# A change to a kernel

A Trainium2 kernel in raw Bass. Each change is traced through the code before it is run; then its result is given, and at the end why.

## The inputs

From the reference program:

~~~python
kernel_name = 'mk_macaron_d1_jaxref_r8_1b28fb'
~~~

The reference program's inputs, by name, type and shape:

~~~text
L0_attn_x: float32 [4, 512, 128]
L0_attn_in_proj_w: float32 [772, 128]
L0_attn_conv_w: float32 [512, 4]
L0_attn_conv_b: float32 [512]
L0_attn_dt_bias: float32 [4]
L0_attn_A_log: float32 [4]
L0_attn_D: float32 [4]
L0_attn_norm_w: float32 [256]
L0_attn_out_proj_w: float32 [128, 256]
L0_attn_ln_w: float32 [128]
L0_attn_ln_b: float32 [128]
L0_ffn_Wr: float32 [128, 8]
L0_ffn_br: float32 [8]
L0_ffn_W1: float32 [8, 128, 512]
L0_ffn_b1: float32 [8, 512]
L0_ffn_W2: float32 [8, 512, 128]
L0_ffn_b2: float32 [8, 128]
~~~

## The kernel

This version passes the check below. Parts that the changes do not touch are left out, as marked.

~~~python
import concourse.bass as bass
# ... lines 2 to 7 stand in the diff
ALU = mybir.AluOpType
ACT = mybir.ActivationFunctionType
AX = mybir.AxisListType
ds = bass.ds
P = 128
BATCH, SEQ, D = 4, 512, 128
TOK = BATCH * SEQ
NT = TOK // P
NC = SEQ // P
NE, HID, KTOP = 8, 512, 2
HC = HID // P
# ... lines 19 to 35 stand in the diff
    def __init__(self, engine, sem):
        self.engine, self.sem, self.base, self.n, self.fixed = engine, sem, 0, 0, 0
    def done(self, instruction):
        instruction.then_inc(self.sem, 1)
        self.n += 1
    def settle(self):
        self.engine.wait_ge(self.sem, self.base + self.n)
    def link(self, instruction):
        self.done(instruction)
        self.settle()
    def enter(self, i, per):
        self.fixed = self.base + self.n
        self.base, self.n, self.per = self.fixed + i * per, 0, per
    def leave(self, count):
# ... lines 50 to 78 stand in the diff
                  ln_w, ln_b, Wr, br, W1, b1, W2, b2, out):
    ctx = ExitStack()
    with ctx:
        def sb(name, shape, dt=F32):
            return ctx.enter_context(nc.sbuf_tensor(name, shape, dt))
        def sem(name):
            return ctx.enter_context(nc.semaphore(name))
        X = sb("X", [P, NT, D])
# ... lines 87 to 94 stand in the diff
        in_rows = sb("in_rows", [P, 6, D])
        in_rows_dt = sb("in_rows_dt", [HEADS, D])
        WT = sb("WT", [P, WCOLS])
# ... lines 98 to 105 left out
        nw = sb("nw", [P, IC])
        diagD = sb("diagD", [P, IC, P])
        lnw = sb("lnw", [P, D])
        lnb = sb("lnb", [P, D])
        ident = sb("ident", [P, P])
# ... lines 111 to 126 stand in the diff
        rt = sb("rt", [P, NT])
        shift = sb("shift", [P, NT])
        rv = sb("rv", [P, NT])
        lg = sb("lg", [P, NT, NE])
        top = sb("top", [P, NT, 8])
        topi = sb("topi", [P, NT, 8], U32)
        topf = sb("topf", [P, NT, KTOP])
        gate = sb("gate", [P, KTOP, NT])
# ... lines 135 to 173 stand in the diff
        dt = sb("dt", [P, NT, HEADS])
# ... lines 175 to 182 stand in the diff
        btok = [sb(f"btok{u}", [P, STATE]) for u in range(2)]
        gm = [sb(f"gm{u}", [P, P]) for u in range(2)]
        seg_rhs = [sb(f"seg_rhs{u}", [P, HEADS, P]) for u in range(2)]
# ... lines 186 to 188 left out
        S = sb("S", [P, INNER])
# ... lines 190 to 192 left out
        y2T = sb("y2T", [P, NC, IC, P])
        sq = [sb(f"sq{u}", [P, IC, P]) for u in range(2)]
        O = sb("O", [P, NT, D + 1])
# ... lines 196 to 202 stand in the diff
        s_w = sem("s_w")
        s_const = sem("s_const")
        s_iota = sem("s_iota")
        s_prep = sem("s_prep")
        s_w1s = sem("s_w1s")
        s_pool = sem("s_pool")
# ... lines 209 to 215 stand in the diff
        s_added = sem("s_added")
        s_rs = sem("s_rs")
# ... lines 218 to 222 left out
        s_gd = sem("s_gd")
        s_ge = sem("s_ge")
# ... lines 225 to 245 stand in the diff
        s_comb_pool = sem("s_comb_pool")
        s_out = sem("s_out")
# ... lines 248 to 277 left out
        s_oc = sem("s_oc")
        s_lnb = sem("s_lnb")
# ... lines 280 to 290 stand in the diff
            else:
                engine.wait_ge(s_xn[0], NC * ((BATCH - 1) * n + max(g, 1)))
        @block.sync
        def _(sp_):
            for g in range(BATCH):
                sp_.dma_start(X[:, g * NC:(g + 1) * NC, :], xf[:, g * NC:(g + 1) * NC, :]).then_inc(s_x[g], 16)
            sp_.dma_start(WrS[:], Wr).then_inc(s_wr, 16)
            sp_.dma_start(BrS[:], br.partition_broadcast(P)).then_inc(s_wr, 16)
            params = [
                (vec_rows[0:NE * HC, :], b1.rearrange("e (c p) -> (e c) p", p=P)),
                (in_rows[:, 0:2, :], in_proj_w[0:INNER, :].rearrange("(c p) d -> p c d", p=P)),
                (in_rows[:, 2:6, :], in_proj_w[INNER:INNER + CONV, :].rearrange("(c p) d -> p c d", p=P)),
                (in_rows_dt[:], in_proj_w[INNER + CONV:INNER + CONV + HEADS, :]),
# ... lines 304 to 310 stand in the diff
            params += [(Dch[k * HD:(k + 1) * HD, c:c + 1], D_skip[2 * c + k:2 * c + k + 1].partition_broadcast(HD))
                       for c in range(IC) for k in range(2)]
            assert len(params) == N_PARAMS
            for dst, src in params:
# ... lines 315 to 332 stand in the diff
            for g in range(BATCH):
                if g < BATCH - 1:
                    sp_.wait_ge(s_comb, 2 + g + 1)
                else:
                    sp_.wait_ge(s_comb_pool, 2)
                sp_.dma_start(of[:, g * NC:(g + 1) * NC, :], X[:, g * NC:(g + 1) * NC, :]).then_inc(s_out, 16)
            sp_.wait_ge(s_out, 16 * BATCH)
# ... lines 340 to 345 left out
        def _(pool):
            g = nc.gpsimd
            st = Steps(pool, s_pool)
            st.done(g.memset(ident[:], 0.0))
# ... lines 350 to 356 stand in the diff
                            pattern=[[-1, P]], channel_multiplier=1).then_inc(s_const, 1)
            g.affine_select(out=upto[:], in_=upto[:], compare_op=ALU.is_ge, fill=0.0, base=0,
# ... lines 359 to 398 stand in the diff
                pool.wait_ge(s_gated, 2 * layer + 2)
                g.tensor_tensor(xb, xb, Y2[:, NT - NC:NT, :], ALU.add).then_inc(s_comb_pool, 1)
            def mixer():
                def segments(q, u):
                    if beyond(q, 2):
                        pool.wait_ge(s_seg, q - 1)
                    g.tensor_tensor(seg_rhs[u][:], upto[:].unsqueeze(1).broadcast_to([P, HEADS, P]),
                                    row(la, q).unsqueeze(2).broadcast_to([P, HEADS, P]), ALU.mult).then_inc(s_segr, 1)
                def mixing(q, u):
# ... lines 408 to 411 left out
                    g.tensor_tensor(mix[u][:], eseg[u][:], gm[u][:].unsqueeze(1).broadcast_to([P, HEADS, P]),
                                    ALU.mult).then_inc(s_mix, 1)
                def squares(q, u):
                    pool.wait_ge(s_sq, q + 1)
                    g.tensor_tensor(sq[u][:, 0, :], sq[u][:, 0, :], sq[u][:, 1, :], ALU.add).then_inc(s_sqs, 1)
# ... lines 417 to 452 left out
        def _(pe):
            mm = nc.tensor.matmul
            def keep_busy(n):
                for _ in range(n):
                    mm(PS[0][:, 0:P], ident[:], ones[:], start=True, stop=True)
            def norm_project(n, rhs, width, besides=None):
                def small(g):
                    bank = PS[1 if g == BATCH - 1 and not besides else 2]
                    pe.wait_ge(s_xnt, BATCH * n + g + 1)
                    for t in range(g * NC, (g + 1) * NC):
                        last = mm(bank[:, t * width:(t + 1) * width], XNT[:, t * P:(t + 1) * P], rhs,
# ... lines 464 to 469 left out
                for groups in ((0, 1), (2, 3)) if besides else ((0, 1), (2,), (3,)):
                    for k in groups:
                        wait_xn(pe, n, k)
                        for c in range(NC):
                            last = nc.tensor.transpose(PS[3 + k][:, c * P:(c + 1) * P], XN[:, k * NC + c, :], ident[:])
                        last.then_inc(s_lnT, 1)
# ... lines 476 to 481 left out
            def weights():
                pe.wait_ge(s_par, PARAMS)
# ... lines 484 to 488 left out
                nc.tensor.transpose(PS[7][:, 260:260 + VECS], vec_rows[:], ident[0:VECS, 0:VECS])
                for c in range(IC):
                    last = nc.tensor.transpose(PS[5][:, c * P:(c + 1) * P], out_rows[:, c * P:(c + 1) * P], ident[:])
# ... lines 492 to 543 stand in the diff
                    if m == 0 and not beyond(n, 1):
                        pe.wait_ge(s_xnt, BATCH + 1)
                    if m >= 2:
                        pe.wait_ge(s_cv, n * TAPS + (m - 1))
# ... lines 548 to 558 left out
                def batch(b, last_batch=False):
# ... lines 560 to 585 left out
                    def s2(c):
# ... lines 587 to 596 left out
                        for h in range(HEADS):
                            last = mm(PS[6][:, h * HD:(h + 1) * HD], mix[u][:, h, :], xdt[u][:, h * HD:(h + 1) * HD],
                                      start=False, stop=True, skip_group_check=True)
                        if c:
                            pe.wait_ge(s_S, b * (NC - 1) + c)
                            last = mm(PS[6][:, INNER:2 * INNER], conv[3][:, tile], S[:], start=True, stop=True,
# ... lines 603 to 624 left out
                    if first:
                        pe.wait_ge(s_la, 1)
                        flat = la[:].rearrange("p t h -> p (t h)")
                        for k, m in enumerate((upto, after, ones)):
                            last = mm(PS[3][:, k * NT * HEADS:(k + 1) * NT * HEADS], m[:], flat, start=True, stop=True)
# ... lines 630 to 683 left out
        def _(act):
            A = nc.scalar.activation
            st = Steps(act, s_act)
            def norm(n, g):
# ... lines 688 to 690 left out
                for t in range(g * NC, (g + 1) * NC):
                    A(XN[:, t, :], X[:, t, :], ACT.Identity, bias=shift[:, t:t + 1],
                      scale=rs[:, t:t + 1]).then_inc(s_xn[1], 1)
            def norm_project(n, besides=None):
                norm(n, 1)
                for g in range(BATCH):
                    act.wait_ge(s_lnT, BATCH * n + g + 1)
                    A(XNT[:, g * SEQ:(g + 1) * SEQ], PS[3 + g][:], ACT.Copy).then_inc(s_xnt, 1)
# ... lines 699 to 701 left out
            def weights():
                act.wait_ge(s_prep, 1)
                act.wait_ge(s_par, PARAMS)
                st.done(A(WT[:, Z0:Z0 + INNER], PS[6][:, 0:INNER], ACT.Copy))
                st.done(A(WT[:, X0:X0 + INNER], PS[6][:, INNER:2 * INNER], ACT.Copy))
                st.done(A(WT[:, X0 + INNER:X0 + CONV], PS[7][:, 0:2 * P], ACT.Copy))
# ... lines 708 to 714 stand in the diff
                st.settle()
                A(WoT[:, 1, :], PS[5][:, P:2 * P], ACT.Copy, scale=nw[:, 1:2]).then_inc(s_w1s, 1)
# ... lines 717 to 749 stand in the diff
                        last = A(Y[:, t, :], Y[:, t, :], ACT.Copy, scale=gate[:, k, t:t + 1])
                        if t < NT - 1:
                            st.done(last)
                    last.then_inc(s_gated, 1)
            def mixer():
                def tap(n, m):
# ... lines 756 to 759 left out
                    A(acc[m][:], PS[m % 2][:], ACT.Identity, bias=cb[:, k:k + 1],
                      scale=cw[:, k, TAPS - 1:TAPS]).then_inc(s_tap, 1)
                def silu(n, m):
                    if m < TAPS:
                        act.wait_ge(s_cv, n * TAPS + (m + 1))
                        if beyond(n, 1):
                            act.wait_ge(s_yp, n * NC)
                        A(conv[BLOCKS[m]][:], acc[m][:], ACT.Silu).then_inc(s_silu, 1)
# ... lines 768 to 775 left out
                def copy_out(q):
                    act.wait_ge(s_o, q + 1)
                    A(row(O, q), PS[4][:, 0:D + 1], ACT.Copy).then_inc(s_oc, 1)
# ... lines 779 to 845 left out
            for t in range(2 * NC):
                last = A(fin[:, t, :], fin[:, t, :], ACT.Copy, scale=rs[:, t:t + 1])
# ... lines 848 to 854 left out
        def _(dve):
# ... lines 856 to 860 left out
                def link(instruction):
                    nonlocal k
                    st.done(instruction)
                    if besides:
                        besides(k)
                        k += 1
                    st.settle()
# ... lines 868 to 897 left out
            def parameters():
                dve.wait_ge(s_par, PARAMS)
                dve.wait_ge(s_w1s, 1)
# ... lines 901 to 903 left out
            def route(layer):
                for part, (lo, hi) in enumerate(((0, EARLIER), (EARLIER, NT))):
                    dve.wait_ge(s_small, 3 * layer + part + 1)
# ... lines 907 to 912 left out
                    for t in range(lo, hi):
                        st.done(v.max_index(topi[:, t, :], top[:, t, :], lg[:, t, :]))
                v.tensor_tensor(gd[:], top[:, :, 1], top[:, :, 0], ALU.subtract).then_inc(s_gd, 1)
# ... lines 916 to 1006 stand in the diff
                for t in range(g * NC, (g + 1) * NC):
                    last = add_choice(1, Y2, t)
                last.then_inc(s_comb, 1)
# ... lines 1010 to 1012 left out
            def first_choice(layer, g):
                dve.wait_ge(s_yl[g], 32 * (layer + 1))
# ... lines 1015 to 1017 left out
                def link(instruction):
                    st.done(instruction)
                    besides()
                    st.settle()
# ... lines 1022 to 1268 left out
~~~

## The check

Each version is built for the chip and then run in the instruction-level simulator with its race detector on. The run must end, and the outputs must be finite and agree with the reference within bounds. A version can fail by a data race, a semaphore race, a deadlock, NaN or inf, wrong values, a read of memory that it has not written, or a refusal by the build. The simulator fills memory that was never written with NaN and refuses most reads of bytes that still belong to an earlier tile.

## Change 1, to the kernel above

~~~diff
--- before.py
+++ after.py
@@ -2,6 +2,7 @@
 from concourse import mybir
 from contextlib import ExitStack
 F32 = mybir.dt.float32
+F16 = mybir.dt.float16
 BF16 = mybir.dt.bfloat16
 I32 = mybir.dt.int32
 U32 = mybir.dt.uint32
@@ -19,17 +20,20 @@
 NG = KTOP * NT
 SLOT_TILES = NG + NE - 1
 TRIO = 3
-LAP = 2 * TRIO
-TURNS = SLOT_TILES // LAP
-assert LAP > SLOT_TILES - TURNS * LAP > 0
+SLOTS = KTOP * TOK
+DENSE = SLOTS // P
+XG_RING, YS_RING = 8, 12
 W1W = HID + HC
+W2W = HC * D + 1
 INNER, STATE, HEADS, HD, TAPS = 256, 128, 4, 64, 4
 CONV = INNER + 2 * STATE
 IC = INNER // P
-VECS = NE * HC + CONV // P + IC
+VECS = NE * HC + CONV // P + IC + NE
 EPS = 1e-5
 LEAST_DECAY = -100.0
 RSQRT_SEED = float(0x5F3759DF)
+ROUND_TO_P = 1.5 * 2.0 ** 30
+MID_PAIR = SLOTS // 2
 Z0, DT0, X0 = 0, INNER, INNER + HEADS
 WCOLS = 2 * INNER + 2 * STATE + HEADS
 class Steps:
@@ -50,29 +54,19 @@
         assert self.n == self.per, (self.n, self.per)
         self.base, self.n = self.fixed + count * self.per, 0
 BLOCKS = (2, 3, 0, 1, 4, 5)
-def early(turn, u):
-    return isinstance(turn, int) and turn * LAP + u < TRIO
 def beyond(i, n):
     return not (isinstance(i, int) and i < n)
-def in_steps(engine, ahead):
-    def step(turn, u):
-        for k in sorted(ahead, reverse=True):
-            t, w = turn + (u + k) // LAP, (u + k) % LAP
-            if not (isinstance(t, int) and t * LAP + w >= SLOT_TILES):
-                ahead[k](t, w)
-    for early_step in range(-max(ahead), 0):
-        for k in sorted(ahead, reverse=True):
-            if early_step + k >= 0:
-                ahead[k](0, early_step + k)
-    for u in range(LAP):
-        step(0, u)
-    with engine.Fori(1, TURNS) as turn:
-        for u in range(LAP):
-            step(turn, u)
-    for u in range(SLOT_TILES - TURNS * LAP):
-        step(TURNS, u)
-def tiles_of(u):
-    return len(range(u, SLOT_TILES, LAP))
+ARRIVALS = [(t,) for t in range(6)] + [(t, t + 1) for t in range(6, DENSE, 2)]
+ARRIVAL_STEP = [t - 2 for t in range(6)] + [4, 5] + [(4 * p + 1) // 3 for p in range(5, DENSE // 2)]
+GROUP_OF = [g for g, tiles in enumerate(ARRIVALS) for _ in tiles]
+LEAVES = [(t, t + 1) for t in range(0, DENSE - 2, 2)] + [(DENSE - 2,), (DENSE - 1,)]
+LEAVE_STEP = [tiles[-1] + NE for tiles in LEAVES[:-2]] + [SLOT_TILES - 1, SLOT_TILES]
+def arrivals_at(step):
+    return [g for g, at in enumerate(ARRIVAL_STEP) if at == step]
+def leaves_at(step):
+    return [m for m, at in enumerate(LEAVE_STEP) if at == step]
+def ring_uses(u, ring):
+    return len(range(u, DENSE, ring))
 def row(tensor, t):
     return tensor[:, ds(t, 1), :].rearrange("p a c -> p (a c)")
 def macaron_block(nc, x, in_proj_w, conv_w, conv_b, dt_bias, A_log, D_skip, norm_w, out_proj_w,
@@ -87,8 +81,7 @@
         XN = sb("XN", [P, NT, D])
         XNT = sb("XNT", [P, TOK])
         W1S = sb("W1S", [P, NE, W1W])
-        W2S = sb("W2S", [P, NE, HC, D])
-        B2S = sb("B2S", [P, NE, D])
+        W2S = sb("W2S", [P, NE, W2W])
         vec_rows = sb("vec_rows", [VECS, P])
         WrS = sb("WrS", [P, NE])
         BrS = sb("BrS", [P, NE])
@@ -111,16 +104,14 @@
         ones = sb("ones", [P, P])
         upto = sb("upto", [P, P])
         after = sb("after", [P, P])
-        before_bf = sb("before_bf", [P, P], BF16)
+        not_before_bf = sb("not_before_bf", [P, P], BF16)
         ones_bf = sb("ones_bf", [P, P], BF16)
         iota_e = sb("iota_e", [P, NE])
         iota_t = sb("iota_t", [P, NT])
         iota_st = sb("iota_st", [P, SLOT_TILES])
-        iota_p = sb("iota_p", [P, 1])
-        iota_b = sb("iota_b", [P, P, NG], BF16)
-        iota_a = sb("iota_a", [P, SLOT_TILES, NG], BF16)
-        no_pair = sb("no_pair", [P, SLOT_TILES])
-        group_row = sb("group_row", [P, NG], BF16)
+        iota_n = sb("iota_n", [P, P], F16)
+        iota_a = sb("iota_a", [P, DENSE, NG], F16)
+        pair = sb("pair", [P, NG])
         stats = sb("stats", [P, NT, 6])
         mv = sb("mv", [P, NT, 2])
         rs = sb("rs", [P, NT])
@@ -135,39 +126,37 @@
         gd = sb("gd", [P, NT])
         ge = sb("ge", [P, NT])
         gr = sb("gr", [P, NT])
-        pick = sb("pick", [P, KTOP, NT, NE])
-        picks_bf = sb("picks_bf", [P, NT * NE], BF16)
-        cnt = sb("cnt", [P, NE, NT])
+        pick = sb("pick", [P, KTOP, NE, NT])
+        picks_bf = sb("picks_bf", [P, NE * NT], BF16)
         run = sb("run", [P, NE, NT])
-        excl = sb("excl", [P, NE, NT])
         n_e = sb("n_e", [P, NE])
         cmp16 = sb("cmp16", [P, NE, NT])
         tiles_e = sb("tiles_e", [P, NE])
         end_e = sb("end_e", [P, NE])
-        adj = sb("adj", [P, NE])
-        base = sb("base", [P, NE, NT])
-        slot_all = sb("slot_all", [P, NT, NE])
-        slot_pick = sb("slot_pick", [P, KTOP, NT, NE])
-        slot = sb("slot", [P, NG])
-        slot_i = sb("slot_i", [P, NG], I32)
-        a_i = sb("a_i", [P, NG], I32)
-        b_i = sb("b_i", [P, NG], I32)
-        a_bf = sb("a_bf", [P, NG], BF16)
-        b_bf = sb("b_bf", [P, NG], BF16)
-        rhs_ids = sb("rhs_ids", [P, 3, SLOT_TILES, NG], BF16)
-        onehot_b = sb("onehot_b", [P, P, NG], BF16)
-        ids_f = sb("ids_f", [P, SLOT_TILES])
-        rows_out = sb("rows_out", [P, SLOT_TILES], I32)
-        rows_in = sb("rows_in", [P, SLOT_TILES], I32)
+        short_e = sb("short_e", [P, NE])
+        slot_all = sb("slot_all", [P, NE, NT])
+        slot_pick = sb("slot_pick", [P, KTOP, NE, NT])
+        slot = sb("slot", [P, KTOP, NT])
+        slot_r = sb("slot_r", [P, NG])
+        a_f = sb("a_f", [P, NG], F16)
+        b_f = sb("b_f", [P, NG])
+        onehot_a = sb("onehot_a", [P, DENSE, NG], F16)
+        onehot_b = sb("onehot_b", [P, NG, P], F16)
+        rows_out = sb("rows_out", [P, DENSE], I32)
+        rows_in = sb("rows_in", [P, DENSE], I32)
         te_cmp = sb("te_cmp", [P, SLOT_TILES, NE])
         te_f = sb("te_f", [P, SLOT_TILES])
         te_i = sb("te_i", [P, SLOT_TILES], I32)
-        XG = [sb(f"XG{u}", [P, D]) for u in range(LAP)]
-        XT = [sb(f"XT{u}", [P, P]) for u in range(TRIO)]
+        start_f = sb("start_f", [P, SLOT_TILES])
+        start_i = sb("start_i", [P, SLOT_TILES], I32)
+        XG = sb("XG", [P, XG_RING, D])
+        XT_all = sb("XT_all", [P, SLOTS + P])
         W1B = [sb(f"W1B{u}", [P, W1W]) for u in range(TRIO)]
+        W2B = [sb(f"W2B{u}", [P, W2W]) for u in range(TRIO)]
         H = [sb(f"H{u}", [P, HC, P]) for u in range(TRIO)]
-        YS = [sb(f"YS{u}", [P, D]) for u in range(LAP)]
-        Y12 = sb("Y12", [P, KTOP, NT, D])
+        YT_all = sb("YT_all", [P, SLOTS + P])
+        YS = sb("YS", [P, YS_RING, D])
+        Y12 = YT_all[:, 0:SLOTS].rearrange("p (k t d) -> p k t d", k=KTOP, t=NT)
         Y1, Y2 = Y12[:, 0, :, :], Y12[:, 1, :, :]
         dtr = sb("dtr", [P, NT, HEADS])
         sp = [sb(f"sp{k}", [P, NT, HEADS]) for k in range(5)]
@@ -175,8 +164,8 @@
         la = sb("la", [P, NT, HEADS])
         decay = sb("decay", [P, 3, NT, HEADS])
         dtd = sb("dtd", [P, NT, HEADS])
-        acc = [sb(f"acc{k}", [P, SEQ]) for k in range(TAPS)]
-        conv = [sb(f"conv{k}", [P, SEQ]) for k in range(TAPS)]
+        acc = [XT_all[:, k * SEQ:(k + 1) * SEQ] for k in range(TAPS)]
+        conv = [XT_all[:, (TAPS + k) * SEQ:(TAPS + k + 1) * SEQ] for k in range(TAPS)]
         gz = Y12
         xdt = [sb(f"xdt{u}", [P, INNER]) for u in range(2)]
         xend = [sb(f"xend{u}", [P, INNER]) for u in range(2)]
@@ -196,7 +185,7 @@
         res, fin = Y1, Y2
         PS = [ctx.enter_context(nc.psum_tensor(f"PS{i}", [P, 512], F32)) for i in range(8)]
         xn_dram = nc.dram_tensor("xn_rows", [TOK, D], F32, kind="Internal").ap()
-        y_dram = nc.dram_tensor("y_rows", [KTOP * TOK + SLOT_TILES * P, D], F32, kind="Internal").ap()
+        y_dram = nc.dram_tensor("y_rows", [SLOTS, D], F32, kind="Internal").ap()
         s_x = [sem(f"s_x{g}") for g in range(BATCH)]
         s_wr = sem("s_wr")
         s_par = sem("s_par")
@@ -209,7 +198,6 @@
         s_side = sem("s_side")
         s_dve = sem("s_dve")
         s_act = sem("s_act")
-        s_ids_p = sem("s_ids_p")
         s_near = sem("s_near")
         s_weighed = sem("s_weighed")
         s_scaled = sem("s_scaled")
@@ -225,21 +213,25 @@
         s_picks = sem("s_picks")
         s_cnt = sem("s_cnt")
         s_ob = sem("s_ob")
-        s_ids = sem("s_ids")
+        s_oa = sem("s_oa")
         s_idp = sem("s_idp")
         s_te = sem("s_te")
         s_rows = sem("s_rows")
-        s_gath = [sem(f"s_gath{u}") for u in range(LAP)]
-        s_sc = [sem(f"s_sc{u}") for u in range(LAP)]
+        s_start = sem("s_start")
+        s_gath = [sem(f"s_gath{u}") for u in range(XG_RING)]
+        s_sc = [sem(f"s_sc{u}") for u in range(YS_RING)]
         s_xt = sem("s_xt")
         s_xtc = sem("s_xtc")
         s_w1 = sem("s_w1")
+        s_w2 = [sem(f"s_w2_{u}") for u in range(TRIO)]
         s_upa = sem("s_upa")
         s_upb = sem("s_upb")
         s_ra = sem("s_ra")
         s_rb = sem("s_rb")
         s_y = sem("s_y")
-        s_yc = sem("s_yc")
+        s_ytw = sem("s_ytw")
+        s_yo = sem("s_yo")
+        s_ysc = sem("s_ysc")
         s_yl = [sem(f"s_yl{g}") for g in range(BATCH)]
         s_gated = sem("s_gated")
         s_comb = sem("s_comb")
@@ -280,11 +272,10 @@
         block = ctx.enter_context(nc.Block())
         xf = x.rearrange("b s d -> (b s) d").rearrange("(t p) d -> p t d", p=P)
         of = out.rearrange("b s d -> (b s) d").rearrange("(t p) d -> p t d", p=P)
-        N_CONST = 10
-        QUARTER = NG // 4
+        N_CONST = 9
         EARLIER = NT - NC
-        N_PARAMS = 12 + 2 * IC
-        WR, PARAMS, WEIGHTS = 16 * 2, 16 * N_PARAMS, 16 * 3
+        N_PARAMS = 13 + 2 * IC
+        WR, PARAMS, WEIGHTS = 16 * 2, 16 * N_PARAMS, 16 * (1 + NE)
         def wait_xn(engine, n, g):
             if g == 1:
                 engine.wait_ge(s_xn[1], NC * (n + 1))
@@ -304,7 +295,8 @@
                 (out_rows[:], out_proj_w),
                 (cw[:], conv_w.rearrange("(c p) k -> p c k", p=P)),
                 (vec_rows[NE * HC:NE * HC + TAPS, :], conv_b.rearrange("(c p) -> c p", p=P)),
-                (vec_rows[NE * HC + TAPS:VECS, :], norm_w.rearrange("(c p) -> c p", p=P)),
+                (vec_rows[NE * HC + TAPS:NE * HC + TAPS + IC, :], norm_w.rearrange("(c p) -> c p", p=P)),
+                (vec_rows[NE * HC + TAPS + IC:VECS, :], b2),
                 (dtb[:], dt_bias.partition_broadcast(P)), (alog[:], A_log.partition_broadcast(P)),
                 (lnw[:], ln_w.partition_broadcast(P)), (lnb[:], ln_b.partition_broadcast(P)),
             ]
@@ -315,18 +307,27 @@
                 sp_.dma_start(dst, src).then_inc(s_par, 16)
             for dst, src in (
                 (W1S[:, :, 0:HID], W1.rearrange("e d h -> d e h")),
-                (W2S[:].rearrange("p e c d -> p (e c) d"), W2.rearrange("e (c p) d -> p (e c) d", p=P)),
-                (B2S[:], b2.partition_broadcast(P)),
+                *((W2S[:, e, 0:HC * D].rearrange("p (c d) -> p c d", c=HC), W2[e].rearrange("(c p) d -> p c d", p=P))
+                  for e in range(NE)),
             ):
                 sp_.dma_start(dst, src).then_inc(s_w, 16)
             xn_v = xn_dram.rearrange("(t p) d -> p t d", p=P)
-            y_v = y_dram[0:KTOP * TOK, :].rearrange("(k t p) d -> k p t d", p=P, k=KTOP)
+            y_v = y_dram.rearrange("(k t p) d -> k p t d", p=P, k=KTOP)
             for layer in range(2):
                 for g in range(BATCH):
                     wait_xn(sp_, 2 * layer, g)
                     sp_.dma_start(xn_v[:, g * NC:(g + 1) * NC, :], XN[:, g * NC:(g + 1) * NC, :]).then_inc(s_xnd, 16)
-                for u in range(LAP):
-                    sp_.wait_ge(s_sc[u], 16 * tiles_of(u) * (layer + 1))
+                sp_.wait_ge(s_te, layer + 1)
+                sp_.wait_ge(s_w1s, 1)
+                sp_.wait_ge(s_w, WEIGHTS)
+                for j in range(SLOT_TILES):
+                    w = j % TRIO
+                    e = sp_.value_load(te_i[0:1, j:j + 1], min_val=0, max_val=NE - 1)
+                    if layer * SLOT_TILES + j >= TRIO:
+                        sp_.wait_ge(s_ytw, layer * SLOT_TILES + j - TRIO + 1)
+                    sp_.dma_start(W2B[w][:], W2S[:, ds(e, 1), :].rearrange("p a d -> p (a d)")).then_inc(s_w2[w], 16)
+                for u in range(YS_RING):
+                    sp_.wait_ge(s_sc[u], 16 * ring_uses(u, YS_RING) * (layer + 1))
                 for g in (0, BATCH - 1, *range(1, BATCH - 1)):
                     for k, Y in enumerate((Y1, Y2)):
                         sp_.dma_start(Y[:, g * NC:(g + 1) * NC, :], y_v[k, :, g * NC:(g + 1) * NC, :]).then_inc(s_yl[g], 16)
@@ -350,7 +351,8 @@
             st.done(g.memset(ones[:], 1.0))
             st.done(g.memset(upto[:], 1.0))
             st.done(g.memset(after[:], 1.0))
-            st.done(g.memset(before_bf[:], 1.0))
+            st.done(g.memset(not_before_bf[:], -1.0))
+            st.done(g.memset(XT_all[:, SLOTS:SLOTS + P], 0.0))
             st.done(g.memset(ones_bf[:], 1.0))
             st.settle()
             g.affine_select(out=ident[:], in_=ident[:], compare_op=ALU.not_equal, fill=1.0, base=0,
@@ -359,40 +361,32 @@
                             pattern=[[1, P]], channel_multiplier=-1).then_inc(s_const, 1)
             g.affine_select(out=after[:], in_=after[:], compare_op=ALU.is_gt, fill=0.0, base=0,
                             pattern=[[-1, P]], channel_multiplier=1).then_inc(s_const, 1)
-            g.affine_select(out=before_bf[:], in_=before_bf[:], compare_op=ALU.is_gt, fill=0.0, base=0,
-                            pattern=[[1, P]], channel_multiplier=-1).then_inc(s_const, 1)
+            g.affine_select(out=not_before_bf[:], in_=not_before_bf[:], compare_op=ALU.is_ge, fill=0.0, base=0,
+                            pattern=[[-1, P]], channel_multiplier=1).then_inc(s_const, 1)
             small = dict(allow_small_or_imprecise_dtypes=True)
             g.iota(iota_e[:], pattern=[[1, NE]], base=0, channel_multiplier=0, **small).then_inc(s_const, 1)
             g.iota(iota_t[:], pattern=[[P, NT]], base=0, channel_multiplier=0, **small).then_inc(s_const, 1)
             g.iota(iota_st[:], pattern=[[1, SLOT_TILES]], base=0, channel_multiplier=0, **small).then_inc(s_const, 1)
-            g.iota(iota_p[:], pattern=[[0, 1]], base=0, channel_multiplier=1, **small).then_inc(s_const, 1)
-            g.iota(no_pair[:], pattern=[[-P, SLOT_TILES]], base=-KTOP * TOK, channel_multiplier=-1, **small).then_inc(s_const, 1)
-            g.iota(group_row[:], pattern=[[P, NG]], base=0, channel_multiplier=0, **small).then_inc(s_const, 1)
-            g.iota(iota_a[:], pattern=[[1, SLOT_TILES], [0, NG]], base=0, channel_multiplier=0, **small).then_inc(s_iota, 1)
-            g.iota(iota_b[:], pattern=[[1, P], [0, NG]], base=0, channel_multiplier=0, **small).then_inc(s_iota, 1)
+            g.iota(iota_n[:], pattern=[[-1, P]], base=0, channel_multiplier=0, **small).then_inc(s_const, 1)
+            g.iota(pair[:], pattern=[[P, NG]], base=-MID_PAIR, channel_multiplier=1, **small).then_inc(s_const, 1)
+            g.iota(iota_a[:], pattern=[[1, DENSE], [0, NG]], base=0, channel_multiplier=0, **small).then_inc(s_iota, 1)
             def experts(layer):
                 pool.wait_ge(s_xnd, 16 * BATCH * (layer + 1))
                 pool.wait_ge(s_rows, layer + 1)
-                def gather(j):
-                    u = j % LAP
-                    if j >= LAP:
-                        pool.wait_ge(s_xt, layer * SLOT_TILES + j - LAP + 1)
-                    g.indirect_dma_start(out=XG[u][:], out_offset=None, in_=xn_dram,
-                                         in_offset=bass.IndirectOffsetOnAxis(ap=rows_in[:, j:j + 1], axis=0)
+                for i in range(DENSE):
+                    u = i % XG_RING
+                    if i >= XG_RING:
+                        pool.wait_ge(s_xt, layer * len(ARRIVALS) + GROUP_OF[i - XG_RING] + 1)
+                    g.indirect_dma_start(out=XG[:, u, :], out_offset=None, in_=xn_dram,
+                                         in_offset=bass.IndirectOffsetOnAxis(ap=rows_in[:, i:i + 1], axis=0)
                                          ).then_inc(s_gath[u], 16)
-                def scatter(j):
-                    u = j % LAP
-                    pool.wait_ge(s_yc, layer * SLOT_TILES + j + 1)
-                    g.indirect_dma_start(out=y_dram, in_=YS[u][:], in_offset=None,
-                                         out_offset=bass.IndirectOffsetOnAxis(ap=rows_out[:, j:j + 1], axis=0)
-                                         ).then_inc(s_sc[u], 16)
-                ahead = LAP + 2
-                for j in range(ahead):
-                    gather(j)
-                for j in range(SLOT_TILES):
-                    if j + ahead < SLOT_TILES:
-                        gather(j + ahead)
-                    scatter(j)
+                for m, tiles in enumerate(LEAVES):
+                    pool.wait_ge(s_ysc, layer * len(LEAVES) + m + 1)
+                    for i in tiles:
+                        u = i % YS_RING
+                        g.indirect_dma_start(out=y_dram, in_=YS[:, u, :], in_offset=None,
+                                             out_offset=bass.IndirectOffsetOnAxis(ap=rows_out[:, i:i + 1], axis=0)
+                                             ).then_inc(s_sc[u], 16)
                 xb = X[:, NT - NC:NT, :]
                 pool.wait_ge(s_gated, 2 * layer + 1)
                 st.link(g.tensor_tensor(xb, xb, Y1[:, NT - NC:NT, :], ALU.add))
@@ -492,52 +486,74 @@
                 last.then_inc(s_prep, 1)
             def experts(layer):
                 pe.wait_ge(s_picks, layer + 1)
-                mm(PS[3][:, 0:NT * NE], before_bf[:], picks_bf[:], start=True, stop=True)
-                mm(PS[4][:, 0:NT * NE], ones_bf[:], picks_bf[:], start=True, stop=True).then_inc(s_cnt, 1)
-                keep_busy(22)
+                mm(PS[4][:, 0:NE * NT], ones_bf[:], picks_bf[:], start=True, stop=True)
+                mm(PS[3][:, 0:NE * NT], not_before_bf[:], picks_bf[:], start=True, stop=True).then_inc(s_cnt, 1)
+                keep_busy(12)
                 pe.wait_ge(s_w1s, 1)
-                pe.wait_ge(s_ids, 2 * (layer + 1))
-                pe.wait_ge(s_ids_p, layer + 1)
+                pe.wait_ge(s_oa, layer + 1)
                 for q in range(NG):
-                    if q % QUARTER == 0:
-                        pe.wait_ge(s_ob, 4 * layer + q // QUARTER + 1)
-                    last = mm(PS[5][:, 0:3 * SLOT_TILES], onehot_b[:, :, q], rhs_ids[:, :, :, q],
+                    pe.wait_ge(s_ob, NG * layer + q + 1)
+                    last = mm(PS[5][:, 0:DENSE], onehot_b[:, q, :], onehot_a[:, :, q],
                               start=(q == 0), stop=(q == NG - 1))
                 last.then_inc(s_idp, 1)
-                keep_busy(10)
-                pe.wait_ge(s_te, layer + 1)
-                B0 = layer * SLOT_TILES
+                keep_busy(14)
+                pe.wait_ge(s_start, layer + 1)
                 pe.wait_ge(s_w, WEIGHTS)
-                def turned(turn, u):
-                    j = turn * LAP + u
-                    pe.wait_ge(s_gath[u], 16 * (layer * tiles_of(u) + turn + 1))
-                    if not (early(turn, u) and u == 0):
-                        pe.wait_ge(s_xtc, B0 + j)
-                    nc.tensor.transpose(PS[0][:, 0:P], XG[u][:], ident[:]).then_inc(s_xt, 1)
-                def up(turn, u):
-                    j = turn * LAP + u
-                    w = u % TRIO
-                    pe.wait_ge(s_xtc, B0 + j + 1)
+                B0, G0, L0 = layer * SLOT_TILES, layer * len(ARRIVALS), layer * len(LEAVES)
+                def arrive(g):
+                    if G0 + g >= 2:
+                        pe.wait_ge(s_xtc, G0 + g - 1)
+                    for k, i in enumerate(ARRIVALS[g]):
+                        u = i % XG_RING
+                        pe.wait_ge(s_gath[u], 16 * (layer * ring_uses(u, XG_RING) + i // XG_RING + 1))
+                        last = nc.tensor.transpose(PS[0][:, (2 * (g % 2) + k) * P:(2 * (g % 2) + k + 1) * P],
+                                                   XG[:, u, :], ident[:])
+                    last.then_inc(s_xt, 1)
+                def up(j):
+                    w = j % TRIO
+                    start = pe.value_load(start_i[0:1, j:j + 1], min_val=0, max_val=SLOTS)
+                    pe.wait_ge(s_xtc, G0 + GROUP_OF[min(j, DENSE - 1)] + 1)
                     pe.wait_ge(s_w1, B0 + j + 1)
+                    if B0 + j >= 2:
+                        pe.wait_ge(s_ra, B0 + j - 1)
+                        pe.wait_ge(s_rb, B0 + j - 1)
                     for half, ready in enumerate((s_upa, s_upb)):
                         for c in range(2):
                             h = 2 * half + c
-                            last = mm(PS[2 + TRIO * half + w][:, c * P:(c + 1) * P], W1B[w][:, h * P:(h + 1) * P],
-                                      XT[w][:], start=True, stop=True)
+                            last = mm(PS[2 + 2 * half + j % 2][:, c * P:(c + 1) * P], W1B[w][:, h * P:(h + 1) * P],
+                                      XT_all[:, ds(start, P)], start=True, stop=True)
                         last.then_inc(ready, 1)
-                def down(turn, u):
-                    j = turn * LAP + u
-                    w = u % TRIO
-                    e = pe.value_load(te_i[0:1, ds(j, 1)], min_val=0, max_val=NE - 1)
+                def down(j):
+                    w = j % TRIO
+                    pe.wait_ge(s_w2[w], 16 * (layer * SLOT_TILES // TRIO + j // TRIO + 1))
                     pe.wait_ge(s_ra, B0 + j + 1)
                     pe.wait_ge(s_rb, B0 + j + 1)
-                    if not (early(turn, u) and u == 0):
-                        pe.wait_ge(s_yc, B0 + j)
+                    if B0 + j >= 2:
+                        pe.wait_ge(s_ytw, B0 + j - 1)
                     for c in range(HC):
-                        last = mm(PS[1][:, 0:D], H[w][:, c, :], W2S[:, ds(e, 1), c, :].rearrange("p a d -> p (a d)"),
+                        last = mm(PS[1 + 6 * (j % 2)][:, 0:P], W2B[w][:, c * D:(c + 1) * D], H[w][:, c, :],
                                   start=(c == 0), stop=(c == HC - 1))
                     last.then_inc(s_y, 1)
-                in_steps(pe, {2: turned, 1: up, 0: down})
+                def leave(m):
+                    pe.wait_ge(s_ytw, B0 + min(LEAVES[m][-1] + NE, SLOT_TILES))
+                    if L0 + m >= 2:
+                        pe.wait_ge(s_ysc, L0 + m - 1)
+                    for k, i in enumerate(LEAVES[m]):
+                        last = nc.tensor.transpose(PS[6][:, (2 * (m % 2) + k) * P:(2 * (m % 2) + k + 1) * P],
+                                                   YT_all[:, i * P:(i + 1) * P], ident[:])
+                    last.then_inc(s_yo, 1)
+                for step in range(-2, SLOT_TILES):
+                    if 0 <= step + 1 < SLOT_TILES:
+                        up(step + 1)
+                    for g in arrivals_at(step):
+                        arrive(g)
+                    if step < SLOT_TILES - 1:
+                        for m in leaves_at(step):
+                            leave(m)
+                    if step >= 0:
+                        down(step)
+                for m in leaves_at(SLOT_TILES - 1) + leaves_at(SLOT_TILES):
+                    leave(m)
             def mixer():
                 def project(n, m):
                     k = BLOCKS[m]
@@ -708,7 +724,8 @@
                 st.done(A(WT[:, DT0:DT0 + HEADS], PS[7][:, 256:256 + HEADS], ACT.Copy))
                 st.done(A(W1S[:, :, HID:W1W], PS[7][:, 260:260 + NE * HC].rearrange("p (e c) -> p e c", e=NE), ACT.Copy))
                 st.done(A(cb[:], PS[7][:, 260 + NE * HC:260 + NE * HC + TAPS], ACT.Copy))
-                st.done(A(nw[:], PS[7][:, 260 + NE * HC + TAPS:260 + VECS], ACT.Copy))
+                st.done(A(nw[:], PS[7][:, 260 + NE * HC + TAPS:260 + NE * HC + TAPS + IC], ACT.Copy))
+                st.done(A(W2S[:, :, HC * D:W2W], PS[7][:, 260 + NE * HC + TAPS + IC:260 + VECS].unsqueeze(2), ACT.Copy))
                 st.done(A(expA[:], alog[:], ACT.Exp))
                 st.settle()
                 st.done(A(WoT[:, 0, :], PS[5][:, 0:P], ACT.Copy, scale=nw[:, 0:1]))
@@ -717,33 +734,50 @@
             def experts(layer):
                 act.wait_ge(s_gd, layer + 1)
                 A(ge[:], gd[:], ACT.Exp).then_inc(s_ge, 1)
-                act.wait_ge(s_ids, 2 * layer + 1)
-                A(rhs_ids[:, 2, :, :], rhs_ids[:, 0, :, :], ACT.Copy, scale=iota_p[:, 0:1]).then_inc(s_ids_p, 1)
                 act.wait_ge(s_te, layer + 1)
                 act.wait_ge(s_w1s, 1)
-                B0 = layer * SLOT_TILES
+                B0, L0 = layer * SLOT_TILES, layer * len(LEAVES)
                 act.wait_ge(s_w, WEIGHTS)
-                def weights_of(turn, u):
-                    j = turn * LAP + u
-                    w = u % TRIO
-                    e = act.value_load(te_i[0:1, ds(j, 1)], min_val=0, max_val=NE - 1)
-                    if not early(turn, u):
+                def weights_of(j):
+                    w = j % TRIO
+                    e = act.value_load(te_i[0:1, j:j + 1], min_val=0, max_val=NE - 1)
+                    if B0 + j >= TRIO:
                         act.wait_ge(s_upb, B0 + j - TRIO + 1)
                         act.wait_ge(s_ra, B0 + j - TRIO + 1)
                         act.wait_ge(s_rb, B0 + j - TRIO + 1)
                     A(W1B[w][:], W1S[:, ds(e, 1), :].rearrange("p a h -> p (a h)"), ACT.Copy).then_inc(s_w1, 1)
-                def relu(turn, u):
-                    j = turn * LAP + u
-                    w = u % TRIO
+                def relu(j):
+                    w = j % TRIO
                     act.wait_ge(s_upb, B0 + j + 1)
                     act.wait_ge(s_w1, B0 + j + 1)
-                    if not early(turn, u):
+                    if B0 + j >= TRIO:
                         act.wait_ge(s_y, B0 + j - TRIO + 1)
                     for c in range(2):
-                        last = A(H[w][:, 2 + c, :], PS[2 + TRIO + w][:, c * P:(c + 1) * P], ACT.Relu,
+                        last = A(H[w][:, 2 + c, :], PS[4 + j % 2][:, c * P:(c + 1) * P], ACT.Relu,
                                  bias=W1B[w][:, HID + 2 + c:HID + 3 + c])
                     last.then_inc(s_rb, 1)
-                in_steps(act, {2: weights_of, 1: relu})
+                def copy_out(m):
+                    act.wait_ge(s_yo, L0 + m + 1)
+                    tiles = LEAVES[m]
+                    for i in tiles:
+                        u = i % YS_RING
+                        if layer * DENSE + i >= YS_RING:
+                            act.wait_ge(s_sc[u], 16 * (layer * ring_uses(u, YS_RING) + i // YS_RING))
+                    u, n = tiles[0] % YS_RING, len(tiles)
+                    A(YS[:, u:u + n, :].rearrange("p t d -> p (t d)"), PS[6][:, 2 * (m % 2) * P:(2 * (m % 2) + n) * P],
+                      ACT.Copy).then_inc(s_ysc, 1)
+                for j in range(TRIO):
+                    weights_of(j)
+                for step in range(-1, SLOT_TILES):
+                    if step + 1 < SLOT_TILES:
+                        relu(step + 1)
+                    if TRIO <= step + 3 < SLOT_TILES:
+                        weights_of(step + 3)
+                    if step < SLOT_TILES - 1:
+                        for m in leaves_at(step):
+                            copy_out(m)
+                for m in leaves_at(SLOT_TILES - 1) + leaves_at(SLOT_TILES):
+                    copy_out(m)
                 act.wait_ge(s_yl[BATCH - 1], 32 * (layer + 1))
                 for k, Y in enumerate((Y1, Y2)):
                     for t in range(NT - NC, NT):
@@ -916,91 +950,89 @@
                 st.settle()
                 st.link(v.tensor_copy(topf[:], topi[:, :, 0:KTOP]))
                 for k in range(KTOP):
-                    st.done(v.tensor_tensor(pick[:, k, :, :], iota_e[:].unsqueeze(1).broadcast_to([P, NT, NE]),
-                                            topf[:, :, k:k + 1].broadcast_to([P, NT, NE]), ALU.is_equal))
+                    st.done(v.tensor_tensor(pick[:, k, :, :], iota_e[:].unsqueeze(2).broadcast_to([P, NE, NT]),
+                                            topf[:, :, k].unsqueeze(1).broadcast_to([P, NE, NT]), ALU.is_equal))
                 st.settle()
-                v.tensor_tensor(picks_bf[:].rearrange("p (t e) -> p t e", e=NE), pick[:, 0, :, :], pick[:, 1, :, :],
+                v.tensor_tensor(picks_bf[:].rearrange("p (e t) -> p e t", e=NE), pick[:, 0, :, :], pick[:, 1, :, :],
                                 ALU.add).then_inc(s_picks, 1)
                 dve.wait_ge(s_cnt, layer + 1)
-                st.link(v.tensor_copy(cnt[:], PS[4][:, 0:NT * NE].rearrange("p (t e) -> p e t", e=NE)))
-                st.link(v.tensor_tensor_scan(run[:].rearrange("p e t -> p (e t)"), ones[:, 0:NT * NE],
-                                             cnt[:].rearrange("p e t -> p (e t)"), 0.0, ALU.mult, ALU.add))
-                st.link(v.tensor_tensor(excl[:], run[:], cnt[:], ALU.subtract))
-                st.link(v.tensor_tensor(n_e[:], run[:, :, NT - 1], excl[:, :, 0], ALU.subtract))
-                st.link(v.tensor_tensor(cmp16[:], n_e[:].unsqueeze(2).broadcast_to([P, NE, NT]),
-                                        iota_t[:].unsqueeze(1).broadcast_to([P, NE, NT]), ALU.is_gt))
-                st.link(v.tensor_reduce(tiles_e[:], cmp16[:], AX.X, ALU.add))
-                st.link(v.tensor_tensor_scan(end_e[:], ones[:, 0:NE], tiles_e[:], 0.0, ALU.mult, ALU.add))
-                st.link(v.tensor_tensor(adj[:], end_e[:], tiles_e[:], ALU.subtract))
-                st.link(v.scalar_tensor_tensor(out=adj[:], in0=adj[:], scalar=float(P), in1=excl[:, :, 0],
-                                               op0=ALU.mult, op1=ALU.subtract))
-                st.link(v.tensor_tensor(base[:], excl[:], adj[:].unsqueeze(2).broadcast_to([P, NE, NT]), ALU.add))
-                st.link(v.tensor_tensor(slot_all[:], PS[3][:, 0:NT * NE].rearrange("p (t e) -> p t e", e=NE),
-                                        base[:].rearrange("p e t -> p t e"), ALU.add))
+                st.link(v.tensor_tensor_scan(run[:].rearrange("p e t -> p (e t)"), ones[:, 0:NE * NT],
+                                             PS[4][:, 0:NE * NT], 0.0, ALU.mult, ALU.add))
+                st.link(v.tensor_tensor(slot_all[:], PS[3][:, 0:NE * NT].rearrange("p (e t) -> p e t", e=NE), run[:],
+                                        ALU.add))
                 for k in range(KTOP):
                     st.done(v.tensor_tensor(slot_pick[:, k, :, :], pick[:, k, :, :], slot_all[:], ALU.mult))
                 st.settle()
-                st.link(v.tensor_reduce(slot[:], slot_pick[:].rearrange("p k t e -> p (k t) e"), AX.X, ALU.add))
-                st.link(v.tensor_copy(slot_i[:], slot[:]))
-                st.done(v.tensor_scalar(a_i[:], slot_i[:], 7, None, ALU.logical_shift_right))
-                st.done(v.tensor_scalar(b_i[:], slot_i[:], P - 1, None, ALU.bitwise_and))
-                st.settle()
-                st.done(v.tensor_copy(a_bf[:], a_i[:]))
-                st.link(v.tensor_copy(b_bf[:], b_i[:]))
-                dve.wait_ge(s_iota, 2)
-                v.tensor_tensor(rhs_ids[:, 0, :, :], iota_a[:], a_bf[:].unsqueeze(1).broadcast_to([P, SLOT_TILES, NG]),
-                                ALU.is_equal).then_inc(s_ids, 1)
-                dve.wait_ge(s_ids, 2 * layer + 1)
-                v.tensor_tensor(rhs_ids[:, 1, :, :], rhs_ids[:, 0, :, :],
-                                group_row[:].unsqueeze(1).broadcast_to([P, SLOT_TILES, NG]), ALU.mult).then_inc(s_ids, 1)
-                for k in range(4):
-                    part = slice(k * QUARTER, (k + 1) * QUARTER)
-                    v.tensor_tensor(onehot_b[:, :, part], iota_b[:, :, part],
-                                    b_bf[:, part].unsqueeze(1).broadcast_to([P, P, QUARTER]),
-                                    ALU.is_equal).then_inc(s_ob, 1)
+                st.link(v.tensor_reduce(slot[:], slot_pick[:].rearrange("p k e t -> p k t e"), AX.X, ALU.add))
+                slots = slot[:].rearrange("p k t -> p (k t)")
+                st.link(v.tensor_scalar(slot_r[:], slots, -(P - 1) / 2, ROUND_TO_P, ALU.add, ALU.add))
+                st.done(v.tensor_scalar(a_f[:], slot_r[:], ROUND_TO_P, 1.0 / P, ALU.subtract, ALU.mult))
+                st.link(v.scalar_tensor_tensor(out=b_f[:], in0=slot_r[:], scalar=ROUND_TO_P, in1=slots,
+                                               op0=ALU.subtract, op1=ALU.subtract))
+                dve.wait_ge(s_iota, 1)
+                v.tensor_tensor(onehot_a[:], iota_a[:], a_f[:].unsqueeze(1).broadcast_to([P, DENSE, NG]),
+                                ALU.is_equal).then_inc(s_oa, 1)
+                for q in range(NG):
+                    v.tensor_scalar(onehot_b[:, q, :], iota_n[:], b_f[:, q:q + 1], pair[:, q:q + 1],
+                                    ALU.is_equal, ALU.mult).then_inc(s_ob, 1)
+                st.link(v.tensor_reduce(n_e[:], PS[4][:, 0:NE * NT].rearrange("p (e t) -> p e t", e=NE), AX.X, ALU.add))
+                st.link(v.tensor_tensor(cmp16[:], n_e[:].unsqueeze(2).broadcast_to([P, NE, NT]),
+                                        iota_t[:].unsqueeze(1).broadcast_to([P, NE, NT]), ALU.is_gt))
                 dve.wait_ge(s_idp, layer + 1)
-                ids = PS[5][:, 0:3 * SLOT_TILES].rearrange("p (k s) -> p k s", k=3)
-                st.link(v.scalar_tensor_tensor(out=ids_f[:], in0=ids[:, 0, :], scalar=1.0, in1=no_pair[:],
-                                               op0=ALU.subtract, op1=ALU.mult))
-                st.link(v.tensor_tensor(ids_f[:], ids_f[:], ids[:, 1, :], ALU.add))
-                st.link(v.tensor_tensor(rows_out[:], ids_f[:], ids[:, 2, :], ALU.add))
+                st.link(v.tensor_scalar(rows_out[:], PS[5][:, 0:DENSE], float(MID_PAIR), None, ALU.add))
                 v.tensor_scalar(rows_in[:], rows_out[:], TOK - 1, None, ALU.bitwise_and).then_inc(s_rows, 1)
+                st.link(v.tensor_reduce(tiles_e[:], cmp16[:], AX.X, ALU.add))
+                st.done(v.scalar_tensor_tensor(out=short_e[:], in0=tiles_e[:], scalar=-float(P), in1=n_e[:],
+                                               op0=ALU.mult, op1=ALU.add))
+                st.link(v.tensor_tensor_scan(end_e[:], ones[:, 0:NE], tiles_e[:], 0.0, ALU.mult, ALU.add))
                 st.link(v.tensor_tensor(te_cmp[:], iota_st[:].unsqueeze(2).broadcast_to([P, SLOT_TILES, NE]),
                                         end_e[:].unsqueeze(1).broadcast_to([P, SLOT_TILES, NE]), ALU.is_ge))
                 st.link(v.tensor_reduce(te_f[:], te_cmp[:], AX.X, ALU.add))
                 v.tensor_scalar(te_i[:], te_f[:], float(NE - 1), None, ALU.min).then_inc(s_te, 1)
+                st.link(v.tensor_tensor(te_cmp[:], te_cmp[:], short_e[:].unsqueeze(1).broadcast_to([P, SLOT_TILES, NE]),
+                                        ALU.mult))
+                st.link(v.tensor_reduce(start_f[:], te_cmp[:], AX.X, ALU.add))
+                st.link(v.scalar_tensor_tensor(out=start_f[:], in0=iota_st[:], scalar=float(P), in1=start_f[:],
+                                               op0=ALU.mult, op1=ALU.add))
+                v.tensor_scalar(start_i[:], start_f[:], float(SLOTS), None, ALU.min).then_inc(s_start, 1)
                 dve.wait_ge(s_ge, layer + 1)
                 st.link(v.tensor_scalar(gr[:], ge[:], 2.0, 2.0, ALU.mult, ALU.add))
                 st.link(v.reciprocal(gate[:, 0, :], gr[:]))
                 st.link(v.tensor_tensor(gate[:, 1, :], gate[:, 0, :], ge[:], ALU.mult))
             def experts(layer):
-                B0 = layer * SLOT_TILES
-                dve.wait_ge(s_te, layer + 1)
+                B0, G0 = layer * SLOT_TILES, layer * len(ARRIVALS)
+                dve.wait_ge(s_start, layer + 1)
                 dve.wait_ge(s_w, WEIGHTS)
-                def copy_xt(turn, u):
-                    j = turn * LAP + u
-                    w = u % TRIO
-                    dve.wait_ge(s_xt, B0 + j + 1)
-                    if not early(turn, u):
-                        dve.wait_ge(s_upb, B0 + j - TRIO + 1)
-                    v.tensor_copy(XT[w][:], PS[0][:, 0:P]).then_inc(s_xtc, 1)
-                def relu(turn, u):
-                    j = turn * LAP + u
-                    w = u % TRIO
+                def copy_xt(g):
+                    dve.wait_ge(s_xt, G0 + g + 1)
+                    lo, n = ARRIVALS[g][0], len(ARRIVALS[g])
+                    v.tensor_copy(XT_all[:, lo * P:(lo + n) * P],
+                                  PS[0][:, 2 * (g % 2) * P:(2 * (g % 2) + n) * P]).then_inc(s_xtc, 1)
+                def relu(j):
+                    w = j % TRIO
                     dve.wait_ge(s_upa, B0 + j + 1)
                     dve.wait_ge(s_w1, B0 + j + 1)
+                    if B0 + j >= TRIO:
+                        dve.wait_ge(s_y, B0 + j - TRIO + 1)
                     for c in range(2):
-                        last = v.tensor_scalar(H[w][:, c, :], PS[2 + w][:, c * P:(c + 1) * P],
+                        last = v.tensor_scalar(H[w][:, c, :], PS[2 + j % 2][:, c * P:(c + 1) * P],
                                                W1B[w][:, HID + c:HID + c + 1], 0.0, ALU.add, ALU.max)
                     last.then_inc(s_ra, 1)
-                def add_bias(turn, u):
-                    j = turn * LAP + u
-                    e = dve.value_load(te_i[0:1, ds(j, 1)], min_val=0, max_val=NE - 1)
+                def add_bias(j):
+                    w = j % TRIO
+                    start = dve.value_load(start_i[0:1, j:j + 1], min_val=0, max_val=SLOTS)
                     dve.wait_ge(s_y, B0 + j + 1)
-                    if beyond(turn, 1):
-                        dve.wait_ge(s_sc[u], 16 * (layer * tiles_of(u) + turn))
-                    v.tensor_tensor(YS[u][:], PS[1][:, 0:D], row(B2S, e), ALU.add).then_inc(s_yc, 1)
-                in_steps(dve, {2: copy_xt, 1: relu, 0: add_bias})
+                    if B0 + j:
+                        dve.wait_ge(s_ytw, B0 + j)
+                    v.tensor_scalar(YT_all[:, ds(start, P)], PS[1 + 6 * (j % 2)][:, 0:P], W2B[w][:, HC * D:W2W], None,
+                                    ALU.add).then_inc(s_ytw, 1)
+                for step in range(-2, SLOT_TILES):
+                    if 0 <= step + 1 < SLOT_TILES:
+                        relu(step + 1)
+                    for g in arrivals_at(step):
+                        copy_xt(g)
+                    if step >= 0:
+                        add_bias(step)
             def combine(layer, g):
                 first_choice(layer, g)
                 side.settle()
~~~

### Trace

1. Hunks in order.
- Constants: F16, SLOTS=4096, DENSE=32, XG_RING=8, YS_RING=12, W2W=513, VECS 38→46, ROUND_TO_P, MID_PAIR=2048; SLOT_TILES stays 39.
- `early`, `in_steps`, `tiles_of` give way to ARRIVALS, LEAVES and their step tables; loops are unrolled.
- W2S becomes [P,8,513] with b2 in column 512; B2S goes.
- New constants `not_before_bf`, `iota_n`, `iota_a`, `pair`.
- New XG ring, XT_all and YT_all [P,4224], W2B, YS ring; Y12 aliases YT_all; acc and conv alias XT_all[:, 0:4096].
- y_dram shrinks to 4096 rows; new s_oa, s_start, s_w2[3], s_ytw, s_yo, s_ysc; N_CONST 9, N_PARAMS 17, WEIGHTS 144.
- Sync: b2 into vec_rows, W2 in 8 DMAs, W2B copied SBUF to SBUF per tile.
- Pool: memset of the XT_all tail, 32 gathers, then scatters.
- PE: arrive (PS[0]), up (PS[2..5]), down (PS[1]/PS[7]), leave (PS[6]).
- ACT: bias column, weights_of, relu, copy_out.
- DVE: dense slot arithmetic, copy_xt, relu, add_bias.

2. Counts. s_const: four affine_selects plus five iotas make 9. s_w: 1+8 DMAs make 144. One param is added, 13+4. The PS[7] transpose ends at column 306, under 512. s_iota gets one increment and is awaited at 1. s_ob gains 32 per layer, matching `NG * layer + q + 1`. s_w2[w] gains 13 DMAs per layer; `layer * SLOT_TILES // TRIO` is 13 at layer 1. ring_uses(u,8)=4; ring_uses(u,12)=3 for u<8, otherwise 2. All agree.

3. Tables. ARRIVALS has 6+13=19 groups. ARRIVAL_STEP has 6+2+11=19 entries: -2..3, 4, 5, then 7, 8, 9, 11, 12, 13, 15, 16, 17, 19, 20. One group per step at most. LEAVES has 15 pairs and 2 singles, with steps 9, 11, …, 37, 38, 39.

4. PSUM PS[0]. Is arrive(g) kept off the bank while copy_xt(g-1) reads it? arrive(g) writes columns `2*(g%2)*P` onward of PS[0], one 2 KiB bank on all 128 partitions. Its own wait is `pe.wait_ge(s_xtc, G0 + g - 1)`, which covers only copy g-2. The Trainium skill, page "PSUM — Partial Sum Buffer", states that two engines on one bank and quadrant collide even at disjoint columns. So another wait must cover copy g-1.
- Steps -2..3: `up(step + 1)` precedes arrive and waits `s_xtc >= GROUP_OF[step+1]+1`. At step -1, up(0) needs 1, meaning copy 0 is done before arrive(1). At step 3, up(4) needs 5, before arrive(5). Closed.
- Step 4: up(5) needs 6, before arrive(6). Step 5: up(6) needs 7, before arrive(7). Closed.
- Step 7: up(8) needs GROUP_OF[8]+1=8, before arrive(8). Closed.
- Step 8: arrive(9) needs copy 8, s_xtc=9. up(9) waits only for 8, and arrive's own wait is 8. The other waits on DVE are `s_ra >= 8` (relu(7), DVE step 6) and down(7)'s `s_ra >= 8`, `s_ytw >= 6` (add_bias(5), step 5). s_w1>=10 comes from weights_of(9), which waited s_ra>=7. The gather of tile 12 waited only `s_xt`. DVE runs copy_xt(8) in its step 7, after relu(8), and PE has observed nothing from there.
Finding: at step 8 the PE transpose into PS[0][:, 256:512] is unordered with the DVE read of PS[0][:, 0:256]. The bytes are disjoint, the bank is the same. In time, up(9) is four fp32 matmuls after down(7), while DVE does relu(8) and then copy_xt(8), so overlap is plausible. Step 9 repeats it: arrive(10) follows up(10), needing only 9, with copy 9 unobserved.

5. PS[6]. leave(m) at step 2m+9 against copy_out(m-1), which ACT runs in step 2m+7 after relu(2m+8). Own wait covers m-2. PE before leave at step s has seen `s_rb >= s` from down(s-1) and up(s+1). That is ACT relu(s-1), issued in ACT step s-2 before copy_out(m-1) in the same step. up(s+1) also waits `s_w1 >= s+2`, weights_of(s+1), issued in step s-2 also before copy_out. So leave(1) at step 11 is unordered with copy_out(0): the same bank pattern, met later than step 8. The last two leaves (m=15, 16) run back to back with only `s_ysc >= m-1`, which is the same gap.

6. Route PSUM. DVE's `tensor_reduce(n_e, PS[4])` runs while PE writes PS[5]; separate banks. up(0) writes PS[2] and PS[4] after `s_start`, which follows those reads. up(j) against relu(j-2) is closed by `s_ra`/`s_rb >= j-1`, and down(j) against add_bias(j-2) by `s_ytw >= j-1`.

7. Slot values. not_before_bf keeps -1 where p>=n, so PS[3] is minus the count from token n on. Adding the inclusive scan gives the dense slot 0..4095. (slot-63.5)+1.5·2^30 rounds at spacing 128: remainder 0 gives -63.5 and 127 gives +63.5, both to 128a. b_f = -b matches iota_n = -n. pair spans -2048..2047, exact in fp16. rows_out = pair+2048, unique. start = 128j + Σ(n_e − 128·tiles_e) over finished experts, which is the dense start; unused tiles clamp to 4096.

8. Is up(j)'s input written? start ≤ 128j and unaligned, so it reads tiles up to j; `GROUP_OF[min(j,31)]+1` covers them. The tail 4096:4224 is memset. start_j ≥ 128j − 127·7 for used tiles, so tile i is final after add_bias(i+7), which `s_ytw >= i+8` covers, and later writes start beyond it. Overlapping add_bias writes are chained by `s_ytw >= B0+j`. The tail of YT_all is written and never read.

9. W2B DMA. The refill waits `s_ytw >= j-2`, add_bias(j-3), which followed down(j-3). One DMA is in flight per s_w2[w]. add_bias's read of the bias column is ordered through s_y.

10. Progress. Gather i waits for arrive of tile i-8, always an earlier group. All gathers are done by step 20, and scatters come after them. copy_out(6), tiles 12 and 13 at step 21, needs scatters 0 and 1, which pool reaches once arrive of tile 23 (group 14, step 15) is done. No cycle.

11. Aliases. Y12 loads wait for all s_sc, hence all leaves; unused late add_bias writes land in the tail and precede leave(16). The mixer's use of acc, conv and gz is left out.

12. Space. In fp32 words per partition, XT_all, YT_all, W1S and W2S take about 16.5 KiB each. acc, conv, Y12, B2S and rhs_ids are freed, about 43 KiB, against about 39 KiB of growth from XT_all, YT_all, W2B and the rings. No overflow is indicated. Whether the builder accepts a register-offset moving operand at width 128, the Trainium skill does not say.

13. Weighing. Values, counts and progress hold. Byte-level hazards are closed, with the dynamic `XT_all[:, ds(start, P)]` read closed by the s_xtc wait. What remains is the same-bank PE write against DVE read on PS[0] from step 8, and against ACT on PS[6] from step 11, with no ordering wait. The forecast is a PSUM bank conflict, first at arrive(9) against copy_xt(8); a detector that compares only bytes would let the version pass.

Verdict before the run: it fails with a data race (chance of passing: 42 in 100).

### Result

The version failed with a data race.

~~~text
PsumBankConflict: PSUM bank conflict (core 0): DVE READ(PS0) and the earlier PE WRITE(PS0) both use PSUM bank 0, partitions 0-31, and nothing orders them: the earlier instruction is PE instruction #214 and engine DVE is only synchronized with PE instructions through #204.
Prior Instruction I-2645 :  PE Matmult wait:S[s_gath5]>=32 out=[dt.float32@PS0_set+384:[[512, 128], [1, 128]]] in=[dt.float32@ident_set:[[128, 128], [1, 128]], dt.float32@XG_set+640:[[1024, 128], [1, 128]]] start_tensor_calc=True stop_tensor_calc=True is_transpose=True tile_size=(128, 128) tile_position=(0, 0)  update:S[s_xt]++1
Current Instruction I-8396 : DVE TensorCopy wait:S[s_xt]>=9 out=[dt.float32@XT_all_set+1280:[[4224, 128], [1, 256]]] in=[dt.float32@PS0_set:[[512, 128], [1, 256]]]  update:S[s_xtc]++1
~~~

## Trying a fix

Step 4 found it: PE #214 is `arrive(9)`'s second transpose (tile 13, `PS0_set+384`); the DVE reader is `copy_xt(8)` at `XT_all_set+1280`. `arrive` must wait for copy g-1. Step 5's `leave` against `copy_out` needs the same cure.

~~~diff
--- before.py
+++ after.py
@@ -502,6 +502,6 @@
                 B0, G0, L0 = layer * SLOT_TILES, layer * len(ARRIVALS), layer * len(LEAVES)
                 def arrive(g):
-                    if G0 + g >= 2:
-                        pe.wait_ge(s_xtc, G0 + g - 1)
+                    if G0 + g:
+                        pe.wait_ge(s_xtc, G0 + g)
                     for k, i in enumerate(ARRIVALS[g]):
                         u = i % XG_RING
@@ -537,6 +537,6 @@
                 def leave(m):
                     pe.wait_ge(s_ytw, B0 + min(LEAVES[m][-1] + NE, SLOT_TILES))
-                    if L0 + m >= 2:
-                        pe.wait_ge(s_ysc, L0 + m - 1)
+                    if L0 + m:
+                        pe.wait_ge(s_ysc, L0 + m)
                     for k, i in enumerate(LEAVES[m]):
                         last = nc.tensor.transpose(PS[6][:, (2 * (m % 2) + k) * P:(2 * (m % 2) + k + 1) * P],
~~~

Each bank now passes from its last reader back to PE before the next transposes, across both layers. Copy g-1 needs only PE work issued before `arrive(g)`, and `copy_out(m-1)` only earlier leaves and scatters, so no cycle appears. No count or space changes. What remains is a later fault that this stop hid: the register-offset accesses to `XT_all` and `YT_all`, or aliases used in left-out mixer lines. The printed lines suggest a pass. Chance of passing: 77 in 100.

The patched version passed the check.

The pass confirms that ordering each group's transposes after the previous group's copy removes the PS[0] conflict; the patched version was not run on a chip. The `leave` hunk was never tested alone. Given up is the overlap of a transpose with the previous copy, so the two column halves no longer serve it. In the forecast, `copy_out(m-1)` needs "only earlier leaves and scatters" is false: ACT issues `relu(step + 1)` ahead of it, which waits on `s_upb`, from an `up` that PE issues before `leave(m)`. "Copy g-1 needs only PE work" is too narrow in the same way: after step -2, DVE issues `relu(step + 1)` ahead of the copy, which also waits on `s_w1` from ACT. The conclusion that no cycle appears stands.

## Why change 1 failed

The Trainium skill, page "PSUM — Partial Sum Buffer", decides it: two engines that access one bank and quadrant at the same time collide even at disjoint columns, so column halves of a bank are no double buffer. Before the change, `turned` waited `pe.wait_ge(s_xtc, B0 + j)`, the previous tile's copy. By that page, a chip on which the two overlap raises PSUM_COLLISION and mostly returns wrong reads (not run).

The trace in hindsight. Step 4 decided it and named the exact pair.

Step 4, "Steps -2..3: `up(step + 1)` precedes arrive", is false at step -2, where no `up` runs; it holds for -1..3.

Step 12, "about 39 KiB of growth", is false: XT_all and YT_all 33, W2B 6 and the rings a net 4 (10 in place of 6) make 43 KiB. "About 16.5 KiB each" is rough for W1S (16.1) and W2S (16.0).

Step 1, "New constants", is false for `iota_a`: the kernel before the change had it, and the change only gives it dtype F16 and DENSE in place of SLOT_TILES.

Settled: the detector checks by bank, not by bytes alone, and the build accepts the register-offset moving operand and the space. Step 5's PS[6] gap recounts correctly, but no run shows it; the patched version closes it too. Step 11 did not trace the mixer's use of the aliases, whose lines are partly left out; the patched version passed with them.

To carry over. When a change double-buffers in two column ranges of one PSUM bank and quadrant that two engines use, and relaxes the writer's wait to two trips back, check for every trip that some wait still orders the write after the previous trip's read. Waits that cover this by accident in early trips can lapse where the step table changes pace.
